# A change to a kernel

A Trainium2 kernel in raw Bass. Each change is traced through the code before it is run; then its result is given, and at the end why.

## The inputs

The reference program's inputs, by name, type and shape:

~~~text
x: float32 [12500, 256]
src: int32 [200000]
dst: int32 [200000]
L0_gnn_W: float32 [256, 512]
L0_gnn_b: float32 [256]
L0_ffn_router_w: float32 [8, 256]
L0_ffn_w1: float32 [8, 256, 256]
L0_ffn_b1: float32 [8, 256]
L0_ffn_w2: float32 [8, 256, 256]
L0_ffn_b2: float32 [8, 256]
~~~

## The kernel

This version passes the check below. Parts that the changes do not touch are left out, as marked.

~~~python
import concourse.bass as bass
from concourse import mybir
from concourse.alu_op_type import AluOpType as ALU
from contextlib import ExitStack
P = 128
N = 12500
D = 256
E = 8
EDGES = 200000
T = (N + P - 1) // P
TAIL = N - (T - 1) * P
NP = T * P
CH = 125
NCH = EDGES // CH
GC = 32
NG = NCH // GC
BITS = 7
EXP0 = 16
POW0 = 4 * 6 + 1
KEPT = 70
LATE = 4
ND = NG // 2
LAG = 2
IB = ND - LAG
PA = ND + 1
KP, KR = 100, 4
H1, H2 = 4, 25
TP = H1 * H2
assert TP >= T
KEY = 16384
B = 7
NB = T // B
G = E * (E - 1) // 2
NT = (N + G * (P - 1)) // P
AHEAD = 4
NW = (NT + AHEAD - 1) // AHEAD
EBITS = 3
ROW = D + 4
PADID = NP - 1
DEPTH = 8
BLK = 9
PAIRS = T // 2
LBANK = [2, 3, 6, 7]
TBANK = [0, 1, 4, 5]
PBANK = [4, 5, 0, 1, 6, 7]
RG = 28
ROUTED = [(n, min(RG, T - n)) for n in range(0, T, RG)]
PIECES = [(n, B) for n in range(0, T - B, B)] + [(91, 4), (95, 3)]
TURNED = [(n, t, min(2, first + more - t)) for n, (first, more) in enumerate(PIECES) for t in range(first, first + more, 2)]
OB = 7
SCALE = 64.0
EPS = 1e-5
def gathered(n):
    return 16 * sum(PIECES[k][1] for k in range(n % 2, n + 1, 2))
def turned(t):
    return sum(at < t for _, at, _ in TURNED)
class Count:
    def __init__(self, eng, sem):
        self.eng, self.sem, self.base, self.n = eng, sem, 0, 0
    def start(self, base):
        self.base, self.n = base, 0
    def done(self, instruction):
        instruction.then_inc(self.sem, 1)
        self.n += 1
    def settle(self):
        self.eng.wait_ge(self.sem, self.base + self.n)
def gnn_moe(nc, x, src_cols, edge_rows, wg, bg, rw, w1, b1, w2, b2, out):
    f32, f16, bf16, i32, u16, u8 = (mybir.dt.float32, mybir.dt.float16, mybir.dt.bfloat16, mybir.dt.int32, mybir.dt.uint16,
                               mybir.dt.uint8)
    ACT = mybir.ActivationFunctionType
    AX = mybir.AxisListType
    ds = bass.ds
    SIZE = {f32: 4, i32: 4, f16: 2, bf16: 2, u16: 2}
    agg_rows = nc.dram_tensor("agg_rows", [NP + P, D], f32).ap()
    tok_rows = nc.dram_tensor("tok_rows", [NP, ROW], f32).ap()
    key_rows = nc.dram_tensor("key_rows", [NCH, 2 * CH], i32).ap()
    ctx = ExitStack()
    with ctx:
        def sb(name, shape, dt):
            return ctx.enter_context(nc.sbuf_tensor(name, shape, dt))
        def sem(name):
            return ctx.enter_context(nc.semaphore(name))
# ... lines 83 to 97 left out
        nid = sb("nid", [P, T], f32)
        gat = sb("gat", [P, T], i32)
        latest_found = sb("latest_found", [P, T], f32)
        field_of = sb("field_of", [P, T], i32)
# ... lines 102 to 125 left out
        arena = sb("arena", [P, arena_bytes], u8)
        class Arena:
            def __init__(self, base, size):
                self.at, self.base, self.size = 0, base, size
            def take(self, shape, dt):
                n = SIZE[dt]
                for s in shape[1:]:
                    n *= s
                a = self.base[0:shape[0], self.at:self.at + n].bitcast(dt)
                self.at += (n + 31) // 32 * 32
                assert self.at <= self.size, self.at
                names = "abcdef"[:len(shape) - 1]
                if len(names) > 1:
                    a = a.rearrange(f"p ({' '.join(names)}) -> p {' '.join(names)}",
                                    **{k: s for k, s in zip(names, shape[1:])})
                return a
        xs = Arena(big, T * D * 4).take([P, T, D], f32)
        one = Arena(arena, arena_bytes)
        lo7 = one.take([CH, NCH], bf16)
        hi1 = one.take([CH, NCH], bf16)
        hi2 = one.take([CH, NCH], bf16)
        prep = Arena(arena, arena_bytes)
        prep.at = one.at
        src_rows = prep.take([P, NCH], i32)
        srcs = src_rows[0:CH, :]
# ... lines 151 to 155 left out
        oh_2 = one.take([CH, GC, H2, 2], bf16)
        weigh = one.take([CH, GC, H1, 2], bf16)
        iota = one.take([P, P, 2], bf16)
        xn = one.take([P, 2, 2, D], f32)
        xh = one.take([P, 2, 2 * D], f16)
        xl = one.take([P, 2, 2 * D], f16)
        pb = one.take([P, 2, 2 * D], f32)
        wst = one.take([P, 2, 2 * D], f32)
        wgf = wst.rearrange("p k d -> p (k d)")
        onesh = one.take([P, P], f16)
        brow = one.take([P, D], f16)
        bpart = xn[0:1, 0, :, :].rearrange("p a d -> p (a d)").bitcast(f16)[:, 0:3 * D].rearrange("p (n d) -> p n d", d=D)
        brest = pb[0:1, 0, 0:D]
        late = Arena(big, T * D * 4)
        late.at = KEPT * D * 4
        vbuf = late.take([P, NG, T], f32)
        two = Arena(arena, arena_bytes)
        t32 = Arena(arena, arena_bytes).take([P, 2, B, D], f32)
        er = two.take([P, 2, B, 2 * CH], i32)
        found = two.take([P, B, CH], f32)
        wm = two.take([P, B], f32)
        wmi = two.take([P, B], i32)
        wabs = two.take([P, B], f32)
        pg = two.take([P, 2, B, D], f32)
        tTh = two.take([P, 4, 2 * D], f16)
        tTl = two.take([P, 4, 2 * D], f16)
        rwx = two.take([P, 2, E], f32)
        rwh = two.take([P, 2, 2, E], f16)
        b2t = two.take([P, E, D], f32)
        three = Arena(big, T * D * 4)
        lgc, ohc = (three.take([P, RG, E], f32) for _ in range(2))
        mx, q1, q2, m2 = (three.take([P, T], f32) for _ in range(4))
        av, bv, uu, vv, ww = (three.take([P, RG], f32) for _ in range(5))
        pidp = three.take([P, T], bf16)
        hot = three.take([P, PAIRS, G, 2], bf16)
        e2v, dv, rv, is1, is2, w2v, w1a, w2a, w1b, w2b = (three.take([P, T], f32) for _ in range(10))
        placed = three.take([P, PAIRS, G, 2], f32)
        counts = three.take([G, T], f32)
        upto = three.take([G, T], f32)
        zeros = three.take([G, T], f32)
        before_i = three.take([G, T], i32)
        part_i = three.take([G, 2, T], i32)
# ... lines 198 to 223 left out
        bank = [ctx.enter_context(nc.psum_tensor(f"bank{i}", [P, 512], f32)) for i in range(8)]
# ... lines 225 to 229 left out
        w_prep = sem("w_prep")
        zeroed, iota_ready, consts_ready = sem("zeroed"), sem("iota_ready"), sem("consts_ready")
        pool_done, vec_done, act_done = sem("pool_done"), sem("vec_done"), sem("act_done")
        self_taken = sem("self_taken")
        std_ready, ln_ready, var_ready = sem("std_ready"), sem("ln_ready"), sem("var_ready")
        onehots_ready, onehots_used = sem("onehots_ready"), sem("onehots_used")
        xn_ready, xt_ready, xh_ready, xl_ready = sem("xn_ready"), sem("xt_ready"), sem("xh_ready"), sem("xl_ready")
        rest_ready, w_high = sem("rest_ready"), sem("w_high")
        g_ready, self_added, agg_copied = sem("g_ready"), sem("self_added"), sem("agg_copied")
        brow_zeroed, bparts_ready, s_brows = sem("brow_zeroed"), sem("bparts_ready"), sem("s_brows")
        agg_stored = [sem("agg_stored0"), sem("agg_stored1")]
        s_brow = sem("s_brow")
        cid_ready, scaled = sem("cid_ready"), sem("scaled")
        quot_ready, hi1_ready, linear_high = sem("quot_ready"), sem("hi1_ready"), sem("linear_high")
        er_full = [sem("er_full0"), sem("er_full1")]
        er_used, gat_ready = sem("er_used"), sem("gat_ready")
        consts3_ready = sem("consts3_ready")
        s_b2, b2_scaled = sem("s_b2"), sem("b2_scaled")
        pg_full = [sem("pg_full0"), sem("pg_full1")]
        pg_used = sem("pg_used")
        t_ready, tt_ready, ttc_ready, lg_ready = sem("t_ready"), sem("tt_ready"), sem("ttc_ready"), sem("lg_ready")
        ttl_ready, rw_ready = sem("ttl_ready"), sem("rw_ready")
        rows_stored = [sem("rows_stored0"), sem("rows_stored1")]
        m2_ready, lexp_ready = sem("m2_ready"), sem("lexp_ready")
        meta_ready, meta_stored = sem("meta_ready"), sem("meta_stored")
        hot_ready, counts_ready, nt_ready, start_ready = (sem("hot_ready"), sem("counts_ready"), sem("nt_ready"),
                                                          sem("start_ready"))
        ends_ready, spread_ready, place_ready, tabp_ready, tab_ready = (
            sem("ends_ready"), sem("spread_ready"), sem("place_ready"), sem("tabp_ready"), sem("tab_ready"))
        on_ready, on_used, gidx_ready = sem("on_ready"), sem("on_used"), sem("gidx_ready")
        onhi_ready, onval_ready = sem("onhi_ready"), sem("onval_ready")
        xg_full = [sem(f"xg_full{i}") for i in range(DEPTH)]
        xd_ready, xth_ready, xtl_ready, h_ready, gelu_ready, hh_ready, hl_ready, y_ready = (
            sem(n) for n in ("xd_ready", "xth_ready", "xtl_ready", "h_ready", "gelu_ready", "hh_ready", "hl_ready",
                             "y_ready"))
        bias_ready, biases_ready, res_ready, oa_ready, o_ready = (
            sem(n) for n in ("bias_ready", "biases_ready", "res_ready", "oa_ready", "o_ready"))
        out_stored = [sem(f"out_stored{i}") for i in range(DEPTH)]
# ... lines 268 to 271 left out
        def key_part(rows, q):
            return rows[q * KP * KR:(q + 1) * KP * KR, :].rearrange("(p r) c -> p (r c)", r=KR)
        def tokens(a, t, n):
            return a[ds(t * P, n * P), :].rearrange("(s p) d -> p s d", p=P)
        def tile(i, u, d):
            return i + (u + d) // DEPTH, (u + d) % DEPTH
        def wait_tile(eng, semaphore, i, u, more):
            count = i * DEPTH + (u + more)
            if not isinstance(count, int) or count > 0:
                eng.wait_ge(semaphore, count)
        def schedule(eng, step):
            known = {}
            if eng is nc.tensor:
                for j in range(-2, NT + 2):
                    load_experts(eng, known, 0, j)
                    step(j // DEPTH, j % DEPTH, j, known)
                return
            for j in range(-2, DEPTH):
                load_experts(eng, known, 0, j)
# ... lines 291 to 301 left out
        def word(eng, k):
            return eng.value_load(tab[0:1, ds(k, 1)])
        def load_experts(eng, known, i, u):
            k = u // AHEAD
            if u % AHEAD == 0 and u < NT:
                known[k] = word(eng, i * (DEPTH // AHEAD) + k)
        def experts_of(known, u):
            codes = known[u // AHEAD] >> (2 * EBITS * (u % AHEAD))
            return [codes & (E - 1), (codes >> EBITS) & (E - 1)]
        @block.sync
        def _(sp):
            def load_x(c):
                sp.dma_start(xs[:, c * x_chunk:(c + 1) * x_chunk, :], tokens(x, c * x_chunk, x_chunk)).then_inc(s_x[c], 16)
            def load_late(c):
                first = KEPT + c * LATE
                n = min(LATE, T - 1 - first)
                sp.dma_start(xs[:, first:first + n, :], tokens(x, first, n)).then_inc(s_late[c], 16)
                if first + n == T - 1:
                    sp.dma_start(xs[0:TAIL, T - 1, :], x[(T - 1) * P:N, :]).then_inc(s_late[c], 16)
            sp.dma_start(src_rows, src_cols).then_inc(s_src, 16)
            sp.wait_ge(s_src, 16)
# ... lines 323 to 330 left out
            sp.wait_ge(s_small, 48)
            sp.dma_start(agg_rows[NP:NP + P, :], bgs[:, :]).then_inc(s_brow, 16)
            sp.wait_ge(brow_zeroed, 1)
            sp.wait_ge(bparts_ready, 1)
# ... lines 335 to 338 left out
            def load_weight(w, e, k):
                sp.dma_start(wst[:, k, :].rearrange("p (c f) -> p c f", c=2),
                             w[ds(e, 1), :, :].rearrange("e (c k) f -> k (e c) f", k=P)).then_inc(s_wst[k], 16)
            def store_agg(i, k):
                sp.wait_ge(agg_copied, i + 1)
                sp.dma_start(agg_rows[ds(2 * i * P, 2 * P), :].rearrange("(k p) d -> p k d", p=P),
                             pb[:, k, :].rearrange("p (k d) -> p k d", k=2)).then_inc(agg_stored[k], 16)
            def store_and_load(i, k, w, e):
                store_agg(i, k)
                sp.wait_ge(w_prep, i - IB)
                load_weight(w, e, k)
            sp.wait_ge(keys_ready, 1)
# ... lines 351 to 376 left out
            for n, (first, more) in enumerate(PIECES):
                sp.wait_ge(t_ready, first + more)
                sp.dma_start(tok_rows[first * P:(first + more) * P, 0:D].rearrange("(s p) d -> p s d", p=P),
                             t32[:, n % 2, 0:more, :]).then_inc(rows_stored[n % 2], 16)
            sp.wait_ge(meta_ready, 1)
            sp.dma_start(tok_rows[:, D:ROW].rearrange("(t p) m -> p t m", p=P), meta[:, :, :]).then_inc(meta_stored, 16)
            for k in range(DEPTH):
                sp.wait_ge(out_stored[k], 16 * len(range(k, NT, DEPTH)))
        @block.gpsimd
        def _(pool):
# ... lines 387 to 428 left out
            for a in range(E - 1):
                g += E - 1 - a
                change = float(a + 3 - E) if a < E - 2 else 0.0
                for r, v in ((0, 1.0 if a < E - 2 else 0.0), (1, change)):
                    did.done(gp.affine_select(out=steps[:, r:r + 1], in_=steps[:, r:r + 1], compare_op=ALU.not_equal,
                                              fill=v, base=-g, pattern=[[0, 1]], channel_multiplier=1))
                did.settle()
            pool.sem_inc(consts3_ready, 1)
            pool.wait_ge(s_keys, 64)
            pool.wait_ge(cid_ready, 1)
            for b in range(NB):
                if b >= 2:
                    pool.wait_ge(er_used, b - 1)
                for s in range(B):
                    t = b * B + s
                    gp.indirect_dma_start(er[:, b % 2, s, :], None, key_rows,
                                          bass.IndirectOffsetOnAxis(cid[:, t:t + 1], 0)).then_inc(er_full[b % 2], 16)
            pool.wait_ge(agg_stored[0], 16 * (T // 4 + 1))
            pool.wait_ge(agg_stored[1], 16 * (T // 4))
            pool.wait_ge(s_brow, 16)
            for n, (first, more) in enumerate(PIECES):
                pool.wait_ge(gat_ready, (first + more - 1) // B + 1)
                if n >= 2:
                    pool.wait_ge(pg_used, n - 1)
                for s in range(more):
                    t = first + s
                    gp.indirect_dma_start(pg[:, n % 2, s, :], None, agg_rows,
                                          bass.IndirectOffsetOnAxis(gat[:, t:t + 1], 0)).then_inc(pg_full[n % 2], 16)
            def gather_tile(j):
                gp.indirect_dma_start(xg[:, j % DEPTH, :], None, tok_rows,
                                      bass.IndirectOffsetOnAxis(gidx[:, j:j + 1], 0)).then_inc(xg_full[j % DEPTH], 16)
            for k in range(2):
                pool.wait_ge(rows_stored[k], 16 * len(PIECES[k::2]))
            pool.wait_ge(gidx_ready, 1)
            pool.wait_ge(meta_stored, 16)
            for j in range(DEPTH):
                gather_tile(j)
            for j in range(NT):
                pool.wait_ge(o_ready, j + 1)
                gp.indirect_dma_start(out, bass.IndirectOffsetOnAxis(gidx[:, j:j + 1], 0), ob[:, j % DEPTH, :], None,
                                      bounds_check=N - 1, oob_is_err=False).then_inc(out_stored[j % DEPTH], 16)
                if j + DEPTH < NT:
                    gather_tile(j + DEPTH)
        @block.scalar
        def _(act):
            sc = nc.scalar
            def take_groups(d):
                act.wait_ge(onehots_used, 2 * d + 2)
                sums = bank[4][:, 0:2 * TP].bitcast(u16).rearrange("p (g t h) -> p g t h", g=2, h=2)
                for h in range(2):
                    g = 2 * d + h
                    last = sc.activation(vbuf[:, ds(g, 1), :].rearrange("p a t -> p (a t)"), sums[:, h, 0:T, 1], ACT.Copy,
                                         scale=pow2[:, ds(g, 1)].bitcast(f32))
                last.then_inc(scaled, 1)
# ... lines 483 to 487 left out
            def row(t):
                return xs[:, ds(t, 1), :].rearrange("p a d -> p (a d)")
            def sums(p, k):
                for h in range(2):
                    last = sc.activation(junk[h], row(2 * p + h), ACT.Identity, accum_out=sumb[:, k, h:h + 1])
                return last
            def means(k):
                adid.done(sc.activation(negm[:, k, :], sumb[:, k, :], ACT.Copy, scale=-1.0 / D))
            def squares(p, k):
                for h in range(2):
                    last = sc.activation(junk[2 + h], row(2 * p + h), ACT.Square, bias=negm[:, k, h:h + 1],
                                         accum_out=sqb[:, k, h:h + 1])
                return last
            def root(k):
                sc.activation(stdb[:, k, :], sqb[:, k, :], ACT.Sqrt, bias=eps[:, :], scale=1.0 / D).then_inc(std_ready, 1)
            def deviation(p, k):
                act.wait_ge(var_ready, p - PA + 1)
                sc.activation(stdb[:, k, :], mvb[:, k, :, 1], ACT.Sqrt, bias=eps[:, :]).then_inc(std_ready, 1)
            def take_self(i, k):
                sc.activation(xs[:, ds(2 * i, 2), :].rearrange("p a d -> p (a d)"), bank[2 + k][:, :], ACT.Copy,
                              scale=1.0 / SCALE).then_inc(self_taken, 1)
            def normalise(i, k):
                for h in range(2):
                    t = 2 * i + h
                    sc.activation(xn[:, k, h, :], xs[:, ds(t, 1), :].rearrange("p a d -> p (a d)"), ACT.Identity,
                                  bias=nmr[:, ds(t, 1)], scale=rstd[:, ds(t, 1)]).then_inc(xn_ready, 1)
            def take_high(i, k, first):
                act.wait_ge(xt_ready, i + 1)
                if not first:
                    act.wait_ge(g_ready, i - 1)
                sc.activation(xh[:, k, :], bank[k][:, :], ACT.Copy).then_inc(xh_ready, 1)
            def take_low(i, k, first):
                act.wait_ge(rest_ready, i + 1)
                if not first:
                    act.wait_ge(g_ready, i - 1)
                sc.activation(xl[:, k, :], bank[7][:, :], ACT.Copy).then_inc(xl_ready, 1)
            def take_products(i, k, first):
                act.wait_ge(g_ready, i + 1)
                if not first:
                    act.wait_ge(agg_stored[k], 8 * (i - k))
                sc.activation(pb[:, k, :], bank[5 + k][:, :], ACT.Copy, scale=1.0 / SCALE).then_inc(agg_copied, 1)
            def high_weight(m, k, ws, e):
                act.wait_ge(s_wst[k], 8 * (m - k) + 16)
                for c in range(2):
                    last = sc.activation(ws[0][c][:, ds(e, 1), :].rearrange("p e f -> p (e f)"),
                                         wst[:, k, c * D:(c + 1) * D], ACT.Copy, scale=SCALE)
                last.then_inc(w_high, 1)
# ... lines 535 to 605 left out
            def copy_transposed(m):
                _, t, n = TURNED[m]
                act.wait_ge(tt_ready, t + n)
                if m >= 4:
                    act.wait_ge(lg_ready, m - 3)
                sc.activation(tTh[:, m % 4, 0:n * D], bank[TBANK[m % 4]][:, 0:n * D], ACT.Copy).then_inc(ttc_ready, 1)
# ... lines 612 to 645 left out
            def high_tokens(i, u):
                wait_tile(act, xd_ready, i, u, 1)
                wait_tile(act, h_ready, i, u, -3)
                sc.activation(xth[:, u % 4, :], bank[u % 2][:, 0:2 * P], ACT.Copy).then_inc(xth_ready, 1)
            def high_hidden(i, u):
                wait_tile(act, gelu_ready, i, u, 1)
                wait_tile(act, y_ready, i, u, -3)
                sc.activation(hh[:, u % 4, :], h32[:, u % 2, :], ACT.Copy).then_inc(hh_ready, 1)
            def gelu(i, u, e):
                wait_tile(act, h_ready, i, u, 1)
                wait_tile(act, hl_ready, i, u, -1)
                for x in range(2):
                    for f in range(2):
                        at = (2 * x + f) * P
                        last = sc.activation(h32[:, u % 2, at:at + P], bank[2 + u % 2][:, at:at + P], ACT.Gelu,
                                             bias=b1s[:, ds(e[x], 1), f], scale=1.0 / SCALE)
                last.then_inc(gelu_ready, 1)
            def first_bias(i, u, e):
                if not isinstance(i, int) or i > 0:
                    act.wait_ge(out_stored[u], 16 * i)
                sc.activation(ob[:, u, :], b2t[:, ds(e[0], 1), :].rearrange("p a d -> p (a d)"), ACT.Identity,
                              bias=xg[:, u, D + 1:D + 2], scale=xg[:, u, D + 2:D + 3]).then_inc(bias_ready, 1)
            def act_step(i, u, j, known):
                if j is None or 0 <= j - 1 < NT:
                    high_hidden(*tile(i, u, -1))
                if j is None or j + 2 < NT:
                    high_tokens(*tile(i, u, 2))
                if j is None or 0 <= j < NT:
                    e = experts_of(known, u if j is None else j)
                    first_bias(i, u, e)
                    gelu(i, u, e)
            schedule(act, act_step)
        @block.tensor
        def _(pe):
            mm = nc.tensor.matmul
            pe.wait_ge(consts_ready, 7)
            def groups_of_chunks(d):
                pe.wait_ge(onehots_ready, d + 1)
                if not isinstance(d, int) or d > 0:
                    pe.wait_ge(scaled, d)
                for h in range(2):
                    for c in range(GC):
                        at = (h * GC + c) // 2
                        last = mm(bank[4][:, h * TP:(h + 1) * TP], oh_lo[:, at, :, c % 2], oh_hi[:, at, :, c % 2],
                                  start=(c == 0), stop=(c == GC - 1))
                    last.then_inc(onehots_used, 1)
            def node_linear(i, k, first, early):
                pe.wait_ge(xl_ready, i + 1)
                if not first:
                    if early:
                        pe.wait_ge(self_taken, i - 1)
                    elif i >= IB + 2:
                        pe.wait_ge(self_added, i - IB - 1)
                    else:
                        pe.wait_ge(self_taken, i - 1)
                    pe.wait_ge(agg_copied, i - 1)
                for h in range(2):
# ... lines 703 to 707 left out
                    for c in range(2):
                        for a, w in ((xh, 0), (xh, 1), (xl, 0)):
                            for to, half in ((bank[2 + k], 0), (bank[5 + k], 1)):
                                last = mm(to[:, h * D:(h + 1) * D], a[:, k, h * D + c * P:h * D + (c + 1) * P],
                                          wgs[:, w, c, half * D:(half + 1) * D],
                                          start=(not early and half == 0 and n == 0), stop=(n == 5))
                            n += 1
                last.then_inc(g_ready, 1)
            def node_transposes(i, k, first):
                pe.wait_ge(xn_ready, 2 * i + 2)
                if not first:
                    pe.wait_ge(xl_ready, i - 1)
                for h in range(2):
                    for c in range(2):
                        last = mm(bank[k][:, h * D + c * P:h * D + (c + 1) * P], xn[:, k, h, c * P:(c + 1) * P],
                                  ident[:, :], start=True, stop=True)
                last.then_inc(xt_ready, 1)
            def node_rest(i, k, first=False):
                if not first:
                    pe.wait_ge(xl_ready, i)
                for h in range(2):
                    for c in range(2):
                        mm(bank[7][:, h * D + c * P:h * D + (c + 1) * P], xn[:, k, h, c * P:(c + 1) * P],
                           ident[:, :], start=(h == 0 and c == 0), stop=False)
                pe.wait_ge(xh_ready, i + 1)
                mm(bank[7][:, :], nidenth[:, :], xh[:, k, :], start=False, stop=True).then_inc(rest_ready, 1)
            def pe_pair(d, k, groups=True):
                known = isinstance(d, int)
                i = d - LAG
                if groups:
                    groups_of_chunks(d)
                if not known or 0 <= i + 1 < T // 2:
                    node_transposes(i + 1, 1 - k, known and i + 1 < 2)
                if not known or i >= 0:
                    node_linear(i, k, known and i < 2, groups)
                if groups and (not known or i + 1 >= 0):
                    node_rest(i + 1, 1 - k, known and i + 1 < 1)
# ... lines 745 to 754 left out
            pe.wait_ge(consts3_ready, 10)
            pe.wait_ge(rw_ready, 1)
            def turn(m):
                n, first, more = TURNED[m]
                if m >= 4:
                    pe.wait_ge(ttl_ready, m - 3)
                for h in range(more):
                    t = first + h
                    pe.wait_ge(t_ready, t + 1)
                    for c in range(2):
                        last = nc.tensor.transpose(bank[TBANK[m % 4]][:, h * D + c * P:h * D + (c + 1) * P],
                                                   t32[:, n % 2, t - PIECES[n][0], c * P:(c + 1) * P], ident[:, :])
                    last.then_inc(tt_ready, 1)
            def logit(m):
                n, first, more = TURNED[m]
                pe.wait_ge(ttl_ready, m + 1)
                for h in range(more):
                    t = first + h
                    to = bank[LBANK[t // RG]][:, t % RG * E:(t % RG + 1) * E]
                    k = 0
                    for c in range(2):
                        for a, w in ((tTh, 0), (tTh, 1), (tTl, 0)):
                            last = mm(to, a[:, m % 4, h * D + c * P:h * D + (c + 1) * P], rwh[:, w, c, :],
                                      start=(k == 0), stop=(k == 5))
                            k += 1
                last.then_inc(lg_ready, 1)
            early = turned(3 * RG)
            for m in range(4):
                turn(m)
            for m in range(4, early):
                logit(m - 4)
                turn(m)
            for m in range(early - 4, early):
                logit(m)
            for m in range(early, early + 4):
                turn(m)
            for m in range(early + 4, len(TURNED)):
                logit(m - 4)
                turn(m)
            for m in range(len(TURNED) - 4, len(TURNED)):
                logit(m)
            blocks = [(n, min(n + BLK, PAIRS)) for n in range(0, PAIRS, BLK)]
            def count(n):
                pe.wait_ge(hot_ready, n + 1)
                first, more = ROUTED[n]
                for t in range(first, first + more):
                    last = mm(bank[2][0:G, t:t + 1], hot[:, t // 2, :, t % 2], ones[:, 0:1], start=True, stop=True)
                return last
            def places_in(n, lhs, what, k):
                first, end = blocks[n]
                return mm(bank[PBANK[n]][:, 0:(end - first) * 2 * G], lhs,
                          what[:, first:end, :, :].rearrange("p t g q -> p (t g q)"), start=(k == 0), stop=(k == 1))
            for n in range(3):
# ... lines 808 to 833 left out
            def tile_in(i, u):
                wait_tile(pe, xtl_ready, i, u, -1)
                pe.wait_ge(xg_full[u], 16 * i + 16)
                for c in range(2):
                    last = nc.tensor.transpose(bank[u % 2][:, c * P:(c + 1) * P], xg[:, u, c * P:(c + 1) * P], ident[:, :])
                last.then_inc(xd_ready, 1)
            def first_layer(e):
                parts = {}
                for x in range(2):
                    for w in range(2):
                        for c in range(2):
                            for f in range(2):
                                part = w1s[w][c][:, ds(e[x], 1), f * P:(f + 1) * P].rearrange("p a f -> p (a f)")
                                pe.lower_ap(part, for_matmul_weights=True)
                                parts[x, w, c, f] = part
                return parts
            def second_layer(e):
                parts = {}
                for x in range(2):
                    for w in range(2):
                        for c in range(2):
                            parts[x, w, c] = w2s[w][c][:, ds(e[x], 1), :].rearrange("p a d -> p (a d)")
                            pe.lower_ap(parts[x, w, c])
                return parts
# ... lines 858 to 870 left out
            def tile_out(i, u, parts):
                wait_tile(pe, hl_ready, i, u, 1)
                wait_tile(pe, o_ready, i, u, -1)
                for x in range(2):
                    to = bank[4 + u % 2][:, x * D:(x + 1) * D]
                    n = 0
                    for c in range(2):
                        for a, w in ((hh, 0), (hl, 0), (hh, 1)):
                            at = (2 * x + c) * P
                            last = mm(to, a[:, u % 4, at:at + P], parts[x, w, c], start=(n == 0), stop=(n == 5))
                            n += 1
                last.then_inc(y_ready, 1)
            def pe_step(i, u, j, known):
                if j is None or j + 2 < NT:
                    tile_in(*tile(i, u, 2))
                if j is None or 0 <= j < NT:
                    tile_hidden(i, u, first_layer(experts_of(known, u if j is None else j)))
                if j is None or 0 <= j - 2 < NT:
                    tile_out(*tile(i, u, -2), second_layer(experts_of(known, (u if j is None else j) - 2)))
            schedule(pe, pe_step)
        @block.vector
        def _(dve):
            ve = nc.vector
            did = Count(dve, vec_done)
            def step(instruction):
                did.done(instruction)
                did.settle()
# ... lines 898 to 903 left out
            def linear_weights():
                dve.wait_ge(s_small, 48)
                dve.wait_ge(linear_high, 1)
                did.done(ve.scalar_tensor_tensor(bpart[:, 1, :], bgs[0:1, :], SCALE, bpart[:, 0, :], ALU.mult, ALU.subtract))
                did.done(ve.scalar_tensor_tensor(brest, bgs[0:1, :], SCALE, bpart[:, 0, :], ALU.mult, ALU.subtract))
                did.settle()
                ve.tensor_tensor(bpart[:, 2, :], brest, bpart[:, 1, :], ALU.subtract).then_inc(bparts_ready, 1)
                dve.wait_ge(s_wg, 16)
                dve.wait_ge(linear_high, 2)
                ve.scalar_tensor_tensor(wgs[:, 1, :, :].rearrange("p a b -> p (a b)"), wgf, SCALE,
                                        wgs[:, 0, :, :].rearrange("p a b -> p (a b)"), ALU.mult, ALU.subtract
                                        ).then_inc(wgs_ready, 1)
            def edge_keys():
                dve.wait_ge(s_edges, 64)
                dve.wait_ge(consts3_ready, 10)
                for q in range(4):
                    dst = keys[q].rearrange("p (r c) -> p r c", r=KR)[:, :, CH:2 * CH]
                    last = ve.tensor_tensor(dst, dst, kcode[0:KP, :].unsqueeze(1).broadcast_to([KP, KR, CH]), ALU.add)
                last.then_inc(keys_ready, 1)
            def statistics(p, k):
                for h in range(2):
                    last = ve.bn_stats(bst3[:, 2 * k + h, :], xs[:, ds(2 * p + h, 1), :].rearrange("p a d -> p (a d)"))
                did.done(last)
            def variance(k):
                for h in range(2):
                    last = ve.bn_aggr(mvb[:, k, h, :], bst3[:, 2 * k + h, :])
                last.then_inc(var_ready, 1)
            def early_reciprocal(p, k):
                dve.wait_ge(std_ready, p + 1)
                did.done(ve.reciprocal(rstd[:, ds(2 * p, 2)], stdb[:, k, :]))
            def early_mean(p, k):
                of = ds(2 * p, 2)
                ve.tensor_tensor(nmr[:, of], negm[:, k, :], rstd[:, of], ALU.mult).then_inc(ln_ready, 1)
            def layer_norm(p, k):
                of = ds(2 * p, 2)
                dve.wait_ge(std_ready, p + 1)
                step(ve.reciprocal(rstd[:, of], stdb[:, k, :]))
                ve.scalar_tensor_tensor(nmr[:, of], mvb[:, k, :, 0], -1.0, rstd[:, of], ALU.mult, ALU.mult
                                        ).then_inc(ln_ready, 1)
            def pairs(table, d):
                return table[:, ds(2 * d * GC, 2 * GC)].rearrange("p (c q) -> p c q", q=2).unsqueeze(2)
            def low_onehots(d, h):
                of = slice(h * GC // 2, (h + 1) * GC // 2)
                ve.tensor_tensor(oh_lo[:, of, :, :], iota[0:CH, :, :].unsqueeze(1).broadcast_to([CH, GC // 2, P, 2]),
                                 lo7[:, ds((2 * d + h) * GC, GC)].rearrange("p (c q) -> p c q", q=2).unsqueeze(2)
                                 .broadcast_to([CH, GC // 2, P, 2]), ALU.is_equal)
            def first_high(d):
                did.done(ve.tensor_tensor(oh_1, iota[0:CH, 0:H1, :].unsqueeze(1).broadcast_to([CH, GC, H1, 2]),
                                          pairs(hi1, d).broadcast_to([CH, GC, H1, 2]), ALU.is_equal))
            def second_high(d):
                ve.tensor_tensor(oh_2, iota[0:CH, 0:H2, :].unsqueeze(1).broadcast_to([CH, GC, H2, 2]),
                                 pairs(hi2, d).broadcast_to([CH, GC, H2, 2]), ALU.is_equal)
            def weigh_high():
                did.done(ve.tensor_tensor(oh_1, oh_1, weigh, ALU.mult))
            def high_products():
                for a in range(H1):
                    last = ve.tensor_tensor(oh_hi[:, :, a * H2:(a + 1) * H2, :], oh_2,
                                            oh_1[:, :, a:a + 1, :].broadcast_to([CH, GC, H2, 2]), ALU.mult)
                last.then_inc(onehots_ready, 1)
            def add_self(i, k):
                dve.wait_ge(g_ready, i + 1)
                xp = xs[:, ds(2 * i, 2), :].rearrange("p a d -> p (a d)")
                ve.scalar_tensor_tensor(xp, bank[2 + k][:, :], 1.0 / SCALE, xp, ALU.mult, ALU.add
                                        ).then_inc(self_added, 1)
            def low_pair(i, k):
                dve.wait_ge(xh_ready, i + 1)
                dve.wait_ge(g_ready, i - 1)
                ve.tensor_tensor(xl[:, k, :], bank[k][:, :], xh[:, k, :], ALU.subtract).then_inc(xl_ready, 1)
            def low_weight(m, k, ws, e):
                dve.wait_ge(w_high, m + 1)
                for c in range(2):
                    high, low = (ws[n][c][:, ds(e, 1), :].rearrange("p e f -> p (e f)") for n in range(2))
                    last = ve.scalar_tensor_tensor(low, wst[:, k, c * D:(c + 1) * D], SCALE, high, ALU.mult, ALU.subtract)
                last.then_inc(w_prep, 1)
# ... lines 978 to 1032 left out
            def node_step(d):
                for c in range(len(s_late)):
                    if 2 * (d + 1) == KEPT + c * LATE:
                        dve.wait_ge(s_late[c], 16 if c < len(s_late) - 1 else 32)
                if d + 1 < T // 2:
                    statistics(d + 1, (d + 1) % 2)
# ... lines 1039 to 1066 left out
            dve.sem_inc(cid_ready, 1)
            ve.memset(xs[:, T - 1, :], 0.0).then_inc(zeroed, 1)
            steps_left = list(range(ND, T // 2 + LAG + 1))
            for d in steps_left[:2]:
                node_step(d)
            for b in range(NB):
# ... lines 1073 to 1081 left out
                step(last)
                dve.sem_inc(er_used, 1)
                step(ve.tensor_reduce(wm, found, AX.X, ALU.max))
                ve.tensor_copy(wmi, wm)
                step(ve.tensor_scalar(wabs, wm, 0.0, float(NP), ALU.is_equal, ALU.mult))
                step(ve.tensor_scalar(wmi, wmi, KEY - 1, None, ALU.bitwise_and))
                ve.tensor_tensor(gat[:, of], wmi, wabs, ALU.add).then_inc(gat_ready, 1)
                for d in steps_left[2 * b + 3:2 * b + 4]:
                    node_step(d)
            def route(c):
                first, n = ROUTED[c]
                dve.wait_ge(lg_ready, turned(first + n))
                of, pairs_of = slice(first, first + n), slice(first // 2, (first + n) // 2)
                def wide(a):
                    return a[:, of].unsqueeze(2).broadcast_to([P, n, E])
                rk = rank.unsqueeze(1).broadcast_to([P, n, E])
                logit = bank[LBANK[c]][:, 0:n * E].rearrange("p (t e) -> p t e", e=E)
                lg, oh = lgc[:, 0:n, :], ohc[:, 0:n, :]
                a, b, u, v, w = (x[:, 0:n] for x in (av, bv, uu, vv, ww))
                step(ve.tensor_reduce(mx[:, of], logit, AX.X, ALU.max))
                step(ve.tensor_tensor(lg, logit, wide(mx), ALU.subtract))
                step(ve.scalar_tensor_tensor(oh, lg, 0.0, rk, ALU.is_equal, ALU.mult))
                step(ve.tensor_reduce(q1[:, of], oh, AX.X, ALU.max))
                step(ve.tensor_tensor(oh, rk, wide(q1), ALU.is_equal))
                step(ve.scalar_tensor_tensor(lg, oh, -1e30, lg, ALU.mult, ALU.add))
                step(ve.tensor_reduce(m2[:, of], lg, AX.X, ALU.max))
                step(ve.tensor_tensor(oh, lg, wide(m2), ALU.is_equal))
                step(ve.tensor_tensor(oh, oh, rk, ALU.mult))
                step(ve.tensor_reduce(q2[:, of], oh, AX.X, ALU.max))
                ve.tensor_tensor(a, q1[:, of], q2[:, of], ALU.max)
                did.done(ve.tensor_tensor(b, q1[:, of], q2[:, of], ALU.min))
                did.settle()
                ve.tensor_scalar(u, a, float(E - 1), None, ALU.add)
                ve.tensor_scalar(v, a, -1.0, float(E), ALU.mult, ALU.add)
                did.done(ve.tensor_tensor(w, a, b, ALU.subtract))
                did.settle()
                step(ve.tensor_tensor(u, u, v, ALU.mult))
                step(ve.scalar_tensor_tensor(pidp[:, of], u, 0.5, w, ALU.mult, ALU.add))
                ve.tensor_tensor(hot[:, pairs_of, :, :], iota2[:, 1:G + 1, :].unsqueeze(1).broadcast_to([P, n // 2, G, 2]),
                                 pidp[:, of].rearrange("p (t q) -> p t q", q=2).unsqueeze(2).broadcast_to([P, n // 2, G, 2]),
                                 ALU.is_equal).then_inc(hot_ready, 1)
            def low_turned(upto):
                while low_turned.done < upto:
                    m = low_turned.done
                    n = TURNED[m][2]
                    dve.wait_ge(ttc_ready, m + 1)
                    if m >= 4:
                        dve.wait_ge(lg_ready, m - 3)
                    ve.tensor_tensor(tTl[:, m % 4, 0:n * D], bank[TBANK[m % 4]][:, 0:n * D], tTh[:, m % 4, 0:n * D],
                                     ALU.subtract).then_inc(ttl_ready, 1)
                    low_turned.done += 1
            low_turned.done = 0
            flat = rws[:, :, :].rearrange("p c e -> p (c e)")
            step(ve.tensor_scalar(rwx.rearrange("p c e -> p (c e)"), flat, SCALE, None, ALU.mult))
            step(ve.tensor_copy(rwh[:, 0, :, :].rearrange("p c e -> p (c e)"), rwx.rearrange("p c e -> p (c e)")))
            ve.tensor_tensor(rwh[:, 1, :, :], rwx, rwh[:, 0, :, :], ALU.subtract).then_inc(rw_ready, 1)
            dve.wait_ge(self_added, T // 2 - IB)
            for n, (first, more) in enumerate(PIECES):
                of = slice(first, first + more)
                dve.wait_ge(pg_full[n % 2], gathered(n))
                step(ve.tensor_tensor(xs[:, of, :], xs[:, of, :], pg[:, n % 2, 0:more, :], ALU.add))
                dve.sem_inc(pg_used, 1)
                for s in range(more):
                    last = ve.bn_stats(bst3[:, s, :], xs[:, first + s, :])
                step(last)
                for s in range(more):
                    last = ve.bn_aggr(mv[:, first + s, :], bst3[:, s, :])
                step(last)
                dve.sem_inc(var_ready, 1)
                if n >= 1:
                    low_turned(turned(first) - 1)
                dve.wait_ge(std_ready, T // 2 + n + 1)
                step(ve.reciprocal(rstd[:, of], std[:, of]))
                ve.scalar_tensor_tensor(nmr[:, of], mv[:, of, 0], -1.0, rstd[:, of], ALU.mult, ALU.mult
                                        ).then_inc(ln_ready, 1)
                if n == 5 or n == 9:
                    route(n // 4 - 1)
                if n == len(PIECES) - 3:
                    low_turned(turned(first))
                    route(2)
            low_turned(len(TURNED))
            ve.tensor_scalar(meta[:, :, 0], std[:, :], 1.0, None, ALU.add)
            ve.tensor_copy(meta[:, :, 1], mv[:, :, 0])
            ve.memset(zeros, 0.0)
            ve.memset(base, 0.0)
            ve.memset(codes, 0.0)
            for n in range(AHEAD):
                ve.memset(places.rearrange("p (k s) -> p s k", s=AHEAD)[:, n, :], float(1 << 2 * EBITS * n))
            route(3)
            dve.sem_inc(m2_ready, 1)
            ve.tensor_tensor(is1, q1, q2, ALU.is_gt)
            ve.tensor_tensor(is2, q1, q2, ALU.is_lt)
            dve.wait_ge(lexp_ready, 1)
            step(ve.tensor_scalar(dv, e2v, 1.0, SCALE, ALU.add, ALU.mult))
            ve.reciprocal(rv, dv)
            dve.wait_ge(counts_ready, 1)
# ... lines 1178 to 1190 left out
            step(ve.tensor_copy(ntb[:, 0:1], gcol_i[:, 1:2]))
            dve.sem_inc(nt_ready, 1)
            ve.tensor_copy(base[32:32 + G, :], part_i[:, 1, :])
            ve.tensor_tensor(w1a, rv, is1, ALU.mult)
# ... lines 1195 to 1208 left out
            ve.tensor_tensor(meta[:, :, 3], w1b, w2b, ALU.add).then_inc(meta_ready, 1)
            for n, first in enumerate(range(0, PAIRS, BLK)):
                of = slice(first, min(first + BLK, PAIRS))
                dve.wait_ge(place_ready, n + 1)
                last = ve.tensor_tensor(placed[:, of, :, :], hot[:, of, :, :],
                                        bank[PBANK[n]][:, 0:(of.stop - first) * 2 * G].rearrange(
                                            "p (t g q) -> p t g q", g=G, q=2), ALU.mult)
            step(last)
# ... lines 1217 to 1221 left out
            step(ve.tensor_copy(halves, half_i))
            def two(row, k):
                return row[:, 2 * OB * k:2 * OB * (k + 1)].rearrange("p (t q) -> p t q", q=2).unsqueeze(2)
            for k in range(PAIRS // OB):
# ... lines 1226 to 1248 left out
            def low_tokens(i, u):
                wait_tile(dve, xth_ready, i, u, 1)
                wait_tile(dve, h_ready, i, u, -3)
                ve.tensor_tensor(xtl[:, u % 4, :], bank[u % 2][:, 0:2 * P], xth[:, u % 4, :], ALU.subtract
                                 ).then_inc(xtl_ready, 1)
            def low_hidden(i, u):
                wait_tile(dve, hh_ready, i, u, 1)
                wait_tile(dve, y_ready, i, u, -3)
                ve.tensor_tensor(hl[:, u % 4, :], h32[:, u % 2, :], hh[:, u % 4, :], ALU.subtract).then_inc(hl_ready, 1)
            def second_bias(i, u, e):
                wait_tile(dve, bias_ready, i, u, 1)
                ve.scalar_tensor_tensor(ob[:, u, :], b2t[:, ds(e[1], 1), :].rearrange("p a d -> p (a d)"),
                                        xg[:, u, D + 3:D + 4], ob[:, u, :], ALU.mult, ALU.add).then_inc(biases_ready, 1)
            def residual(i, u):
                wait_tile(dve, biases_ready, i, u, 1)
                ve.scalar_tensor_tensor(ob[:, u, :], xg[:, u, 0:D], xg[:, u, D:D + 1], ob[:, u, :], ALU.mult, ALU.add
                                        ).then_inc(res_ready, 1)
            def first_expert(i, u):
                wait_tile(dve, y_ready, i, u, 1)
                wait_tile(dve, res_ready, i, u, 1)
                ve.scalar_tensor_tensor(ob[:, u, :], bank[4 + u % 2][:, 0:D], xg[:, u, D + 2:D + 3], ob[:, u, :],
                                        ALU.mult, ALU.add).then_inc(oa_ready, 1)
            def second_expert(i, u):
                wait_tile(dve, oa_ready, i, u, 1)
                ve.scalar_tensor_tensor(ob[:, u, :], bank[4 + u % 2][:, D:2 * D], xg[:, u, D + 3:D + 4], ob[:, u, :],
                                        ALU.mult, ALU.add).then_inc(o_ready, 1)
# ... lines 1275 to 1291 left out
def kernel(x, src, dst, L0_gnn_W, L0_gnn_b, L0_ffn_router_w, L0_ffn_w1, L0_ffn_b1, L0_ffn_w2, L0_ffn_b2):
# ... lines 1293 to 1312 left out
    args = [nc.dram_tensor(k, v.shape, mb.dt.from_np(v.dtype), kind="ExternalInput").ap() for k, v in arrays.items()]
    out = nc.dram_tensor("out", (N, D), mb.dt.float32, kind="ExternalOutput").ap()
# ... lines 1315 to 1317 left out
~~~

## The check

Each version is built for the chip and then run in the instruction-level simulator with its race detector on. The run must end, and the outputs must be finite and agree with the reference within bounds. A version can fail by a data race, a semaphore race, a deadlock, NaN or inf, wrong values, a read of memory that it has not written, or a refusal by the build. The simulator fills memory that was never written with NaN and refuses most reads of bytes that still belong to an earlier tile. The race detector takes semaphore waits and drains, with what follows from them, as order. Queue order serves between TensorE's matmuls and transposes, except in the row-tile case below; on another engine it does not order a compute instruction's write after an earlier compute instruction's read, whatever the distance. It also counts as data races, when nothing orders them, two engines on one PSUM bank and 32-partition quadrant, reads included; two matmuls from different row tiles of one tiling mode into one bank and quadrant; and two Pool instructions in which different Q7 cores both read or both write the same 16 partitions, the cores being counted from each operand's start partition. A wait on an engine's compute instruction covers its earlier compute instructions. Most reads of SBUF or PSUM bytes last written under another tensor's name are refused, padding included.

## Change 1, to the kernel above

~~~diff
--- before.py
+++ after.py
@@ -44,14 +44,12 @@
 TBANK = [0, 1, 4, 5]
 PBANK = [4, 5, 0, 1, 6, 7]
 RG = 28
-ROUTED = [(n, min(RG, T - n)) for n in range(0, T, RG)]
+ROUTED = [(0, 28), (28, 28), (56, 20), (76, 22)]
 PIECES = [(n, B) for n in range(0, T - B, B)] + [(91, 4), (95, 3)]
 TURNED = [(n, t, min(2, first + more - t)) for n, (first, more) in enumerate(PIECES) for t in range(first, first + more, 2)]
 OB = 7
 SCALE = 64.0
 EPS = 1e-5
-def gathered(n):
-    return 16 * sum(PIECES[k][1] for k in range(n % 2, n + 1, 2))
 def turned(t):
     return sum(at < t for _, at, _ in TURNED)
 class Count:
@@ -171,12 +169,13 @@
         vbuf = late.take([P, NG, T], f32)
         two = Arena(arena, arena_bytes)
         t32 = Arena(arena, arena_bytes).take([P, 2, B, D], f32)
+        t32_end = 2 * B * D * SIZE[f32]
         er = two.take([P, 2, B, 2 * CH], i32)
         found = two.take([P, B, CH], f32)
         wm = two.take([P, B], f32)
         wmi = two.take([P, B], i32)
         wabs = two.take([P, B], f32)
-        pg = two.take([P, 2, B, D], f32)
+        two.at += t32_end
         tTh = two.take([P, 4, 2 * D], f16)
         tTl = two.take([P, 4, 2 * D], f16)
         rwx = two.take([P, 2, E], f32)
@@ -245,8 +244,7 @@
         er_used, gat_ready = sem("er_used"), sem("gat_ready")
         consts3_ready = sem("consts3_ready")
         s_b2, b2_scaled = sem("s_b2"), sem("b2_scaled")
-        pg_full = [sem("pg_full0"), sem("pg_full1")]
-        pg_used = sem("pg_used")
+        summed = [sem(f"summed{n}") for n in range(len(PIECES))]
         t_ready, tt_ready, ttc_ready, lg_ready = sem("t_ready"), sem("tt_ready"), sem("ttc_ready"), sem("lg_ready")
         ttl_ready, rw_ready = sem("ttl_ready"), sem("rw_ready")
         rows_stored = [sem("rows_stored0"), sem("rows_stored1")]
@@ -446,14 +444,13 @@
             pool.wait_ge(agg_stored[0], 16 * (T // 4 + 1))
             pool.wait_ge(agg_stored[1], 16 * (T // 4))
             pool.wait_ge(s_brow, 16)
+            pool.wait_ge(self_taken, IB)
+            pool.wait_ge(self_added, T // 2 - IB)
             for n, (first, more) in enumerate(PIECES):
                 pool.wait_ge(gat_ready, (first + more - 1) // B + 1)
-                if n >= 2:
-                    pool.wait_ge(pg_used, n - 1)
-                for s in range(more):
-                    t = first + s
-                    gp.indirect_dma_start(pg[:, n % 2, s, :], None, agg_rows,
-                                          bass.IndirectOffsetOnAxis(gat[:, t:t + 1], 0)).then_inc(pg_full[n % 2], 16)
+                for t in range(first, first + more):
+                    gp.indirect_dma_start(xs[:, t, :], None, agg_rows, bass.IndirectOffsetOnAxis(gat[:, t:t + 1], 0),
+                                          compute_op=ALU.add).then_inc(summed[n], 16)
             def gather_tile(j):
                 gp.indirect_dma_start(xg[:, j % DEPTH, :], None, tok_rows,
                                       bass.IndirectOffsetOnAxis(gidx[:, j:j + 1], 0)).then_inc(xg_full[j % DEPTH], 16)
@@ -770,7 +767,8 @@
                 pe.wait_ge(ttl_ready, m + 1)
                 for h in range(more):
                     t = first + h
-                    to = bank[LBANK[t // RG]][:, t % RG * E:(t % RG + 1) * E]
+                    c = max(n for n, (at, _) in enumerate(ROUTED) if at <= t)
+                    to = bank[LBANK[c]][:, (t - ROUTED[c][0]) * E:(t - ROUTED[c][0] + 1) * E]
                     k = 0
                     for c in range(2):
                         for a, w in ((tTh, 0), (tTh, 1), (tTl, 0)):
@@ -778,7 +776,7 @@
                                       start=(k == 0), stop=(k == 5))
                             k += 1
                 last.then_inc(lg_ready, 1)
-            early = turned(3 * RG)
+            early = turned(ROUTED[3][0])
             for m in range(4):
                 turn(m)
             for m in range(4, early):
@@ -1135,12 +1133,9 @@
             step(ve.tensor_scalar(rwx.rearrange("p c e -> p (c e)"), flat, SCALE, None, ALU.mult))
             step(ve.tensor_copy(rwh[:, 0, :, :].rearrange("p c e -> p (c e)"), rwx.rearrange("p c e -> p (c e)")))
             ve.tensor_tensor(rwh[:, 1, :, :], rwx, rwh[:, 0, :, :], ALU.subtract).then_inc(rw_ready, 1)
-            dve.wait_ge(self_added, T // 2 - IB)
             for n, (first, more) in enumerate(PIECES):
                 of = slice(first, first + more)
-                dve.wait_ge(pg_full[n % 2], gathered(n))
-                step(ve.tensor_tensor(xs[:, of, :], xs[:, of, :], pg[:, n % 2, 0:more, :], ALU.add))
-                dve.sem_inc(pg_used, 1)
+                dve.wait_ge(summed[n], 16 * more)
                 for s in range(more):
                     last = ve.bn_stats(bst3[:, s, :], xs[:, first + s, :])
                 step(last)
@@ -1156,7 +1151,7 @@
                                         ).then_inc(ln_ready, 1)
                 if n == 5 or n == 9:
                     route(n // 4 - 1)
-                if n == len(PIECES) - 3:
+                if n == len(PIECES) - 4:
                     low_turned(turned(first))
                     route(2)
             low_turned(len(TURNED))
~~~

### Trace

1. Hunks in order.
- `ROUTED` becomes (0,28), (28,28), (56,20), (76,22). `gathered` goes.
- `pg` goes; `two.at += t32_end` keeps its space.
- `pg_full`/`pg_used` are replaced by `summed[0..14]`.
- Pool: two new waits (`self_taken`, `self_added`), then indirect gathers with `compute_op=ALU.add` straight into `xs[:, t, :]`.
- PE `logit`: bank and column come from `ROUTED`. `early = turned(ROUTED[3][0])`.
- DVE: the `self_added` wait, the add and the `pg_used` increment go; `summed[n]` is awaited. `route(2)` moves from n=12 to n=11.

2. Constants. T=98, NG=50, ND=25, IB=23. `range(0, 91, 7)` gives 13 pieces, plus (91,4) and (95,3), so 15. `TURNED` has 4 entries per seven-tile piece, then 2 and 2: 56.

3. Space. `t32_end` = 2·7·256·4 = 14336 bytes, a multiple of 32 and equal to the old `pg`. Hence `tTh`, `tTl`, `rwx`, `rwh` and `b2t` keep their addresses and the total is unchanged. `t32` is still bytes 0 to 14336, over `er` (14000) and part of `found`. `t32` rows follow `ln_ready` of the piece loop, which DVE reaches after its last stepped `found` reduction.

4. Is the accumulating gather legal? It is issued from Pool, f32 to f32, and the Trainium skill's DMA page gives accumulate to SWDGE, direct or indirect. The destination names each element of tile t once; only source rows may repeat (the bias row NP for nodes without edges), which is allowed. Offsets `gat` are awaited through `gat_ready`: piece 0 needs 1, piece 14 needs 97//7+1 = 14 = NB.

5. The same page warns that an accumulate loses other writes to its bytes while in flight. Who else writes `xs`? `take_self` (ACT) for i<23 and `add_self` (DVE) for i=23..48, 26 pairs. Pool waits for `self_taken` 23 and `self_added` 49−23 = 26. Can `self_taken` reach 23? `node_linear` at i=24 already waits for i−1 = 23, so yes. Loads and the `memset` of tile 97 precede the statistics and the add of their pair. Different t touch different 1024-byte rows, so two accumulates never share bytes.

6. Earlier reads of `xs`: ACT `normalise` feeds `xn_ready`, PE, `g_ready`, then the last `add_self` on DVE. DVE `bn_stats` reads precede that `add_self` on the engine, and a wait on a compute instruction covers the engine's earlier compute instructions. ACT sums for early pairs precede `take_self`. All are behind the two Pool waits.

7. Does Pool waiting there close a cycle? All `er` gathers are issued before it, and every `node_step` lies in the DVE text before the piece loop. `add_self` needs `g_ready`, which needs no gather from the piece loop. `agg_stored` totals of 25 and 24 stores already demand all 49 pairs. No cycle appears.

8. Semaphores. Piece n posts 16·more on its own `summed[n]`: 112 for n=0..12, 64 for 13, 48 for 14; DVE waits for exactly that. No other increment reaches it, so no partial count can pass. Twelve more semaphores are used; the printed ones come to roughly a hundred, with a few lists left out, against the 256 on the core, of which some are reserved.

9. Removed DVE waits. The old `step(add)` also settled earlier DVE work. What now stands before `bn_stats` overwrites `bst3`? For n=0, earlier `bn_aggr` reads in `variance` precede the last `add_self`, whose `self_added` Pool awaited before posting `summed[0]`. For n≥1, `step(last)` after `bn_aggr` settles the reads. ACT's earlier reads of `nmr`/`rstd` are behind the same chain. Each `bn_stats` reads `xs` after its `summed[n]`; ACT reads after `ln_ready`, hence after the DMA as well.

10. `three` lies over `xs` in `big`. Bytes: lgc+ohc 1792, four T vectors 1664, five RG vectors 640, pidp 224, hot 5504, sum 9824, so tiles 0..9. `route(0)` at n=5 writes them; pieces 0 and 1 (tiles 0..13) are awaited by `summed[0]`, `summed[1]`. ACT's reads for `t32` are behind `lg_ready` 16. The later vectors and `placed` (to about tile 24) are written after the loop or within finished tiles.

11. Logit layout. Is any `TURNED` entry split across routes? Piece 10 starts at 70: entries 70, 72, 74 (74 and 75), 76 alone. So tile 75 ends in entry 42, and tile 76 is entry 43. `turned(76)` = 43, so `early` = 43. Tile 75: c=2, bank 6, columns 152..159. Tile 76: c=3, bank 7, columns 0..7. Tile 97: columns 168..175. The inner `for c in range(2)` reuses c, but `to` is already formed and c is recomputed for the next h. `route` reads 0:n*E of the same bank; n is 20 and 22, both within RG, and pairs 28..38 and 38..49 have matching widths 10 and 11.

12. Bank conflict at `route(2)`? It waits `lg_ready` 43, that is logits 0..42, all bank 6 writes. Logit 43 onward writes bank 7, turns write banks 0, 1, 4, 5. `route(3)` awaits 56. Bank 7's earlier user, ACT `take_low`, is long finished behind `agg_stored`.

13. Deadlock around `early`. PE: logits 39..42 come before turn 43 and need `ttl_ready` 43. DVE at n=11 runs `low_turned(44−1)`, giving exactly 43, before `std_ready`. Turn 43 needs tile 76, piece 10, already normalised. Then `low_turned(44)` comes after `ln_ready` of n=11; it needs copy 43, which needs `tt_ready` 77 (one per tile, since the increment is in the h loop) and `lg_ready` 40. Both arrive. `route(2)` then passes.

14. Next: turns 44..46 need piece 11, whose `ln_ready` is already posted. Logit 43 needs `ttl_ready` 44, given. Turn 47 needs `ttl_ready` 44. At n=12 `low_turned(47)` needs `lg_ready` up to 43, given. At n=13 `low_turned(51)` needs `lg_ready` 47 from logit 46, which needs `ttl_ready` 47, given at n=12. At the end, low 55 needs `lg_ready` 52, and logit 51 stands before turn 55. No cycle.

15. Open: ACT's order of copies in the piece loop is left out. The one new demand is that copy 43 comes before ACT waits for `var_ready` of n=12. The old code demanded the matching copy 47 before that of n=13; an even loop satisfies both, though a special case cannot be excluded.

16. Weighing. No printed line yields a fault. The riskiest new access is the read-modify-write of `xs` by DMA, closed by `pool.wait_ge(self_added, T // 2 - IB)` with the `self_taken` wait, and by `summed[n]` on the consumer side. The remaining risk is the unseen ACT order, a possible deadlock. The forecast is a pass.

Verdict before the run: it passes the check (chance of passing: 84 in 100).

### Result

The version passed the check. It also gave the right result on a Trainium2 chip.

## Why change 1 passed

A near version failed with a data race:

~~~text
RaceCondition: Single-core race (core 0)
WRITE(arena) without proper synchronization with prior op READ(arena) which is Activation instruction #710, but this WRITE is only synchronized with Activation instructions through #708.
Prior Instruction I-3077 : ACT Activation out=[dt.float32@arena_set+6944:[[17664, 128], [1, 256]]] in=[dt.float32@arena_set:R[Activation_tmp_3075][[17664, 128], [1, 256]], dt.float32@arena_set+1037:[[17664, 128], [1, 1]], dt.float32@arena_set+1038:[[17664, 128], [1, 1]], 0] func=ActivationFunctionType.Identity  update:S[bias_ready]++1
[cut]
~~~

From that version to this one:

~~~diff
--- before.py
+++ after.py
@@ -176,5 +176,5 @@
         wmi = two.take([P, B], i32)
         wabs = two.take([P, B], f32)
-        two.at = t32_end
+        two.at += t32_end
         tTh = two.take([P, 4, 2 * D], f16)
         tTl = two.take([P, 4, 2 * D], f16)
~~~

The place most easily broken is the arena space that `pg` leaves. By rule of the code, `take` hands out bytes from `at`. In the kernel before the change `pg` fills bytes 17632 to 31968. `two.at += t32_end` adds the same 14336, so `b2t` stays at 40288 to 48480.

The near version's `two.at = t32_end` moves the cursor back to 14336 and puts `b2t` at 22656 to 30848. The named Activation is `first_bias`: it signals `bias_ready` and takes bias and scale from elements 1037 and 1038. With `xg` at element 0 (its allocation is not printed), that is slot 3. Its output at element 6944 then puts `ob` at bytes 24704 to 32896, over most of `b2t`. So expert bias rows are read where the low hidden halves (`hl`) and output tiles are written, and no wait orders the reported read and write. The writer is cut from the message: likely `low_hidden` on DVE, a write into `hl`, synchronized with ACT only through #708. On these addresses the bias rows would also be overwritten; that version on a chip is not run. With `+=`, `b2t` starts above the end of `ob`.

The accumulating gathers are kept right by `pool.wait_ge(self_taken, IB)`, `pool.wait_ge(self_added, T // 2 - IB)` and `dve.wait_ge(summed[n], 16 * more)`. The Trainium skill's DMA page allows accumulation from Pool and warns that another write to the same bytes is lost if it lands while the accumulate is in flight. The two Pool waits put every other writer of `xs` before the gathers, and the wait on `summed[n]` puts the reads after them.

The trace in hindsight. The forecast was right. Step 3 decided the space question: 14336 equals the old `pg`, so every later buffer keeps its address. Steps 4 to 6 closed the read-modify-write on `xs`, and steps 11 to 14 the new routing split at tile 76.

Recounted: 56 `TURNED` entries, `early` 43, `summed` counts 112, 64 and 48, 9824 bytes up to the end of `hot`.

Step 15 rested on the left-out ACT order of copies; the pass settles that no deadlock arises there. Step 8 estimated the semaphores because some lines are left out; the build settles that they fit. Step 7 relied in part on `node_step` calls that are not printed.

To carry over. When a buffer is removed from a bump-allocated arena that several phases share, recompute the byte ranges of the buffers after it, above all one that lives on into the next phase. Check whether the cursor line adds a size or sets an address.
